# A change to a kernel

A Trainium2 kernel in raw Bass. Each change is traced through the code before it is run; then its result is given, and at the end why.

## The inputs

The reference program's inputs, by name, type and shape:

~~~text
x: float32 [8, 100, 512]
ctx_2048: float32 [8, 361, 512]
mask_BxSxS2_ff0: float32 [8, 100, 361]
L0_xattn_decay: float32 []
L0_xattn_W_in: float32 [512, 512]
L0_xattn_b_in: float32 [512]
L0_xattn_W_out: float32 [512, 512]
L0_xattn_b_out: float32 [512]
L0_xattn_gamma: float32 [512]
L0_xattn_beta: float32 [512]
L0_ffn_w1: float32 [2048, 512]
L0_ffn_w2: float32 [512, 2048]
L0_ffn_gamma: float32 [512]
L1_xattn_wq: float32 [512, 512]
L1_xattn_bq: float32 [512]
L1_xattn_wk: float32 [512, 512]
L1_xattn_bk: float32 [512]
L1_xattn_wv: float32 [512, 512]
L1_xattn_bv: float32 [512]
L1_xattn_wo: float32 [512, 512]
L1_xattn_bo: float32 [512]
L1_ffn_gate_w: float32 [8, 512]
L1_ffn_gate_b: float32 [8]
L1_ffn_bias: float32 [8]
L1_ffn_w1: float32 [8, 352, 512]
L1_ffn_b1: float32 [8, 352]
L1_ffn_w2: float32 [8, 512, 352]
L1_ffn_b2: float32 [8, 512]
~~~

## The kernel

This version passes the check below. Parts that the changes do not touch are left out, as marked.

~~~python
from contextlib import ExitStack
import concourse.bass as bass
from concourse import mybir
ALU = mybir.AluOpType
ACT = mybir.ActivationFunctionType
AX = mybir.AxisListType
F32 = mybir.dt.float32
F32R = mybir.dt.float32r
BF16 = mybir.dt.bfloat16
FP8 = mybir.dt.float8e4
I32 = mybir.dt.int32
B, S, D = 8, 100, 512
T = 361
P = 128
KC = D // P
NT = 3
TC = -(-T // NT)
TP = 364
# ... lines 19 to 21 left out
FF = 2048
FC = FF // P
NW = 4
# ... lines 25 to 31 left out
MAGIC = 1.5 * 2.0 ** 23
QMAX = 127.0
def block_kernel(nc, x, ctxT, mask, decay, win, b_in, wout, b_out, gamma0, beta0, w1, w2, gammaf,
                 wq, bq, wk, bk, wv, bv, wo, bo, gate_w, gate_b, gate_bias, ew1, eb1, ew2, out):
    with ExitStack() as whole:
# ... lines 37 to 39 left out
        def sem(name):
            if name not in sems:
                sems[name] = whole.enter_context(nc.semaphore(name))
            return sems[name]
# ... lines 44 to 47 left out
        def after(count):
            return count + 1
# ... lines 50 to 53 left out
        CT = sb(whole, "CT", [P, B, KC * TP])
        VS = sb(whole, "VS", [P, B * NT * VW])
        XR = sb(whole, "XR", [P, B, D])
        ident = sb(whole, "ident", [P, P])
        identb = sb(whole, "identb", [P, P], BF16)
        ones = sb(whole, "ones", [P, P])
        before = sb(whole, "before", [P, P])
        zeros = sb(whole, "zeros", [P, P])
        cols = sb(whole, "cols", [P, 48])
        ps = whole.enter_context(nc.psum_tensor("ps", [P, 8, 512], F32))
        def vs(b):
            return VS[:, bass.ds(b * (NT * VW), NT * VW)]
        a = ExitStack()
        wkH, wkL = sb(a, "wkH", [P, KC, D], F32R), sb(a, "wkL", [P, KC, D], F32R)
        wvH, wvL = sb(a, "wvH", [P, KC, D], F32R), sb(a, "wvL", [P, KC, D], F32R)
        cxH, cxL = sb(a, "cxH", [P, KC, TP], F32R), sb(a, "cxL", [P, KC, TP], F32R)
        w1s = sb(a, "w1s", [P, KC * D])
        w2s = sb(a, "w2s", [P, KC * D])
        w1q = w1s[:].bitcast(FP8)
        w2q = w2s[:].bitcast(FP8)
        h = sb(a, "h", [P, FF])
        hq = sb(a, "hq", [P, FF], BF16)
        hqT = sb(a, "hqT", [P, FC, S], BF16)
        xq, y, xb = sb(a, "xq", [P, D]), sb(a, "y", [P, D]), sb(a, "xb", [P, D])
        xqb = sb(a, "xqb", [P, D], BF16)
        xqT = sb(a, "xqT", [P, KC, S], BF16)
        summB = sb(a, "summB", [P, D])
        gamma0B, beta0B, gammafB = sb(a, "gamma0B", [P, D]), sb(a, "beta0B", [P, D]), sb(a, "gammafB", [P, D])
        kvw, xm = sb(a, "kvw", [P, KC, B]), sb(a, "xm", [P, KC, B])
        biases = sb(a, "biases", [P, 3, KC])
        st6 = sb(a, "st6", [P, 6])
        mv = sb(a, "mv", [P, 2])
# ... lines 86 to 88 left out
        tk = sb(a, "tk", [P, 24])
        asum = sb(a, "asum", [P, 2, NW])
        wsc = sb(a, "wsc", [P, 2, 4])
        cw, krow = h[:, 0:TP], h[:, TP:2 * TP]
        junk = [h[:, (2 + i) * TP:(2 + i) * TP + T] for i in range(3)]
        summ, boutB = xq[0:B, :], y[0:B, :]
        a.close()
        def stage(i):
            at = 2 * NT * VW + (i % NW) * WP
# ... lines 98 to 103 left out
        KH = sb(bb, "KH", [P, KC, TP], F32R)
        qH, qL = sb(bb, "qH", [P, KC, S], F32R), sb(bb, "qL", [P, KC, S], F32R)
        K3 = sb(bb, "K3", [3 * HD, HEADS, TP], F32R)
        q3 = sb(bb, "q3", [3 * HD, HEADS, S], F32R)
        maskS = sb(bb, "maskS", [P, 2, T + 1])
        sN = sb(bb, "sN", [P, 2, TP])
        pE = sb(bb, "pE", [P, 2, NT * TC + 1])
        pT = sb(bb, "pT", [P, 2, NT, S])
# ... lines 112 to 115 left out
        g2 = sb(bb, "g2", [P, D])
# ... lines 117 to 121 left out
        t1 = sb(bb, "qt", [P, KC, S])
# ... lines 123 to 151 left out
        picked = sb(cc, "picked", [P, 2, B, D])
        cc.close()
        C_MAGIC, C_NMAGIC, C_HALF, C_DEC, C_K, C_SUM = 0, 1, 2, 3, 4, 5
        C_EXP = 6
        def batches(eng, body):
            body(0, 0, 0, True, False)
            with eng.Fori(0, B // 2 - 1) as it:
# ... lines 159 to 164 stand in the diff
                body(it * 2 + 1, 1, it)
                body(it * 2 + 2, 0, it + 1)
            for s in range(NBLK + 1 - peeled, NBLK + 1):
                body(s, s % 2, s // 2)
        def started(s):
            return not isinstance(s, int) or s > 0
        def within(s, ahead):
# ... lines 172 to 175 left out
        def chain(eng, name, per):
            class Chain:
                def turn(self, t):
                    self.base, self.k = t * per, 0
                def __call__(self, ins, by_itself=False):
                    self.k += 1
                    ins.then_inc(sem(name), 1)
                    if by_itself:
                        alone(eng, (name, self.base + self.k))
                    else:
                        eng.wait_ge(sem(name), self.base + self.k)
                def end(self):
                    assert self.k == per, (name, self.k)
            return Chain()
# ... lines 190 to 196 left out
        def turn_done(eng, name, b, r):
            for q in range(2):
                eng.wait_ge(sem(f"{name}{q}"), after(b * 8 + 2 * r + 2))
        def stacked(eng, b):
            for r in range(HPC):
                eng.wait_ge(sem(f"kq_in{r}"), (b + 1) * 96)
        def alone(eng, *waits):
            for name, v in waits:
                eng.wait_ge(sem(name), v)
            eng.sem_inc(sem("gone_on"), 1)
        block = whole.enter_context(nc.Block())
        @block.sync
        def _(sp):
            sp.dma_start(cols[:, C_DEC:C_DEC + 1], decay.partition_broadcast(P)).then_inc(sem("biases_in"), 16)
            sp.dma_start(biases[:, 0, :], b_in).then_inc(sem("biases_in"), 16)
            sp.dma_start(biases[:, 1, :], bk).then_inc(sem("biases_in"), 16)
            sp.dma_start(CT[:, 0, :], ctxT[0]).then_inc(sem("ctx_in0"), 16)
            sp.dma_start(stage(0), wk).then_inc(sem("stage_in0"), 16)
            sp.dma_start(stage(1), wv).then_inc(sem("stage_in1"), 16)
            for c in range(2):
# ... lines 217 to 227 stand in the diff
                sp.dma_start(t[0:S, :], src.partition_broadcast(S)).then_inc(sem("vec_in"), 16)
            for c in range(NW):
                sp.wait_ge(sem("ternary"), c + 1)
                sp.dma_start(stage(2 + c), w2[c]).then_inc(sem(f"stage_in{(2 + c) % NW}"), 16)
            sp.wait_ge(sem("consts"), 1)
            for i in range(NBLK // 4):
                sp.dma_start(slots_in[i * 4 * P:(i + 1) * 4 * P].rearrange("(p r) (q c) -> p (r q) c", r=4, c=P),
                             zeros[:].unsqueeze(1).to_broadcast([P, 4 * D // P, P])).then_inc(sem("slots_zero"), 16)
            sp.wait_ge(sem("summ_ready"), 1)
            sp.dma_start(summ_dram, summ).then_inc(sem("scratch_out"), 16)
            sp.wait_ge(sem("scratch_out"), 16)
            with sp.Fori(0, B) as b:
                sp.wait_ge(sem("summ_used"), after(b))
                sp.dma_start(summB[0:S], summ_dram[b].partition_broadcast(S)).then_inc(sem("summ_in"), 16)
# ... lines 242 to 245 left out
            for t, src in ((bvB, bv), (boB, bo)):
                sp.dma_start(t[0:S, :], src.partition_broadcast(S)).then_inc(sem("bvo_in"), 16)
# ... lines 248 to 251 left out
            sp.dma_start(swoB[0:S, :], swo_dram.partition_broadcast(S)).then_inc(sem("bvo_in"), 16)
            for j in range(2):
                sp.dma_start(maskS[0:S, j, 0:T], mask[j]).then_inc(sem(f"mask_in{j}"), 16)
            def expert_loads(b, j, more):
                stacked(sp, b)
                sp.dma_start(CT[:, b, 0:KC * EH], ew1[b]).then_inc(sem("experts_in"), 16)
# ... lines 258 to 266 left out
            def stack_batch(b, first):
                low = CT[:, b, :].bitcast(F32R).rearrange("p (k t) -> p k t", k=KC)
# ... lines 269 to 280 left out
            with sp.Fori(0, B // 2 - 1) as it:
# ... lines 282 to 288 left out
            sp.dma_start(gbB[0:S, 0, :], gate_b.partition_broadcast(S)).then_inc(sem("c_in"), 16)
            sp.dma_start(gbB[0:S, 1, :], gate_bias.partition_broadcast(S)).then_inc(sem("c_in"), 16)
            sp.dma_start(b1B[:], eb1.partition_broadcast(P)).then_inc(sem("c_in"), 16)
# ... lines 292 to 307 left out
            for b in range(B):
                sp.wait_ge(sem("combined"), b + 1)
                sp.dma_start(out[b], XR[0:S, b, :]).then_inc(sem("out"), 16)
            sp.wait_ge(sem("out"), 16 * B)
        @block.gpsimd
        def _(g):
# ... lines 314 to 322 left out
            step(g.memset(ones[:], 1.0))
            step(g.memset(zeros[:], 0.0))
            g.memset(cols[:, C_MAGIC:C_MAGIC + 1], MAGIC)
            g.memset(cols[:, C_NMAGIC:C_NMAGIC + 1], -MAGIC)
            g.memset(cols[:, C_HALF:C_HALF + 1], -0.5).then_inc(sem("consts"), 1)
            g.wait_ge(sem("consts"), 1)
            def rsqrt(dst, src, tmp, eps, tag, count, width=1):
                g.tensor_scalar(tmp, src, eps, None, ALU.add).then_inc(sem(tag + "_t"), 1)
                g.wait_ge(sem(tag + "_t"), count)
                half = cols[0:S, C_HALF:C_HALF + 1]
                half = half if width == 1 else half.to_broadcast([S, width])
# ... lines 334 to 346 stand in the diff
                alone(g, ("mvA", b * 2 + 2))
                rsqrt(tk[0:S, 3:4], mv[0:S, 1:2], tk[0:S, 2:3], LN_EPS, "rsA", b * 3 + 2).then_inc(sem("rsF"), 1)
                alone(g, ("rsF", b + 1))
                g.tensor_scalar(tk[0:S, 4:5], mv[0:S, 1:2], tk[0:S, 3:4], tk[0:S, 3:4], ALU.mult, ALU.mult)\
                 .then_inc(sem("msF"), 1)
                alone(g, ("msF", b + 1))
# ... lines 353 to 365 stand in the diff
            g.wait_ge(sem("a_done"), 4)
            for i in range(2):
                g.memset(pE[0:S, i, T:NT * TC + 1], 0.0).then_inc(sem("pool_setup"), 1)
            def low_keys(b):
                g.wait_ge(sem("kH"), b + 1)
                g.tensor_tensor(CT[:, b, :].bitcast(F32R), CT[:, b, :],
                                KH[:].rearrange("p k t -> p (k t)").bitcast(F32), ALU.subtract)\
                 .then_inc(sem("kL"), 1)
            def rstd_b(b):
                alone(g, ("mvB", b + 1))
                rsqrt(tb[0:S, 1:2], mvb[0:S, 1:2], tb[0:S, 0:1], LN_EPS, "rsB_t", b + 1).then_inc(sem("rsB"), 1)
            def with_bo(b):
                g.wait_ge(sem("x3"), after(b))
                g.tensor_tensor(xbo[0:S], XR[0:S, b, :], boB[0:S], ALU.add).then_inc(sem("xbo"), 1)
            def body(b, j, u, first, last):
                if not first:
                    with_bo(b - 1)
                if not last:
                    rstd_b(b + 1)
                    low_keys(b + 1)
# ... lines 386 to 388 left out
            batches(g, body)
# ... lines 390 to 416 left out
        def _(act):
            act.wait_ge(sem("biases_in"), 48)
            act.activation(cols[:, C_EXP:C_EXP + 1], cols[:, C_DEC:C_DEC + 1], ACT.Exp, scale=-1.0)\
               .then_inc(sem("decay_exp"), 1)
            act.wait_ge(sem("stage_in0"), 16)
            act.copy(wkH[:].rearrange("p k n -> p (k n)"), stage(0)).then_inc(sem("wkvH"), 1)
# ... lines 423 to 428 stand in the diff
                    act.wait_ge(sem(f"stage_in{slot}"), 16 * (w + 1 + (slot < 2)))
                    if w + c:
# ... lines 431 to 453 stand in the diff
                for m in range(4):
# ... lines 455 to 465 stand in the diff
            for w in range(2):
                for j in range(KC):
                    act.activation(wst[:, w, j, :], wst[:, w, j, :], ACT.Identity, bias=cols[:, C_MAGIC:C_MAGIC + 1],
                                   scale=wsm[:, 2, w, j:j + 1]).then_inc(sem("wq_round"), 1)
            for i in range(0, 8, 2):
                act.wait_ge(sem("wq_t"), i + 1)
                act.copy(wqT[:, i // KC, i % KC, :], ps[:, i, 0:D // 2].bitcast(BF16)).then_inc(sem("wqT_act"), 1)
            def high_keys(b, first):
                if not first:
                    stacked(act, b - 1)
                act.copy(KH[:].rearrange("p k t -> p (k t)"), CT[:, b, :]).then_inc(sem("kH"), 1)
            def turned_x(b):
                act.wait_ge(sem("xq2_t"), b + 1)
                act.copy(xq2T[:].rearrange("p k s -> p (k s)"), ps[:, 7, 0:KC * S // 2].bitcast(BF16))\
                   .then_inc(sem("xq2T"), 1)
            def turned_o(b):
                act.wait_ge(sem("oq_t"), b + 1)
                act.copy(oQT[:].rearrange("p k s -> p (k s)"), ps[:, 7, 0:KC * S // 2].bitcast(BF16))\
                   .then_inc(sem("oQT"), 1)
            def body(b, j, u, first, last):
                for h_ in range(HEADS + (TURN if last else 0)):
                    if h_ < HEADS:
                        r, n = h_ % 2, b * 8 + h_ // 2
                        act.wait_ge(sem(f"masked{r}"), after(n + 1))
                        act.wait_ge(sem(f"p_turned{r}"), after(n))
                        act.activation(pE[0:S, r, 0:T], sN[0:S, r, 0:T], ACT.Exp, scale=-1.0,
                                       bias=nmx[0:S, h_:h_ + 1]).then_inc(sem(f"exp{r}"), 1)
                    at_turn = behind(b, h_ - TURN, first)
                    if at_turn:
                        bt, ht = at_turn
                        r, n = ht % 2, bt * 8 + ht // 2
                        act.wait_ge(sem(f"p_turned{r}"), after(n + 1))
                        act.wait_ge(sem(f"pv{r}"), after(n))
                        act.copy(pT[0:TC, r].rearrange("p c s -> p (c s)"), ps[0:TC, 2 + r, 0:NT * S])\
                           .then_inc(sem(f"p_copied{r}"), 1)
                    if h_ == 5 and not last:
                        high_keys(b + 1, False)
                    if h_ == 6 and not last:
                        turned_x(b + 1)
                    if h_ == 10 and not first:
                        turned_o(b - 1)
# ... lines 507 to 509 left out
            batches(act, body)
            turned_o(B - 1)
            act.wait_ge(sem("oQT"), after(B))
            act.copy(cols[:, 21:22], cols[:, 1:2]).then_inc(sem("b_done"), 1)
            act.wait_ge(sem("b_done"), 4)
            for b in range(B):
                act.wait_ge(sem("z_t"), b + 1)
                act.copy(zT[:, b % 2].rearrange("p k s -> p (k s)"), ps[:, b % 2, 0:KC * S]).then_inc(sem("zT"), 1)
            act.wait_ge(sem("gap"), 1)
            act.activation(gate[0:S, 1], gate[0:S, 0], ACT.Exp).then_inc(sem("gap_exp"), 1)
            def step(s, j, u):
                if started(s):
                    act.wait_ge(sem("h_turned"), s)
                    act.copy(hTe[0:EC, 1 - j].rearrange("p c s -> p (c s)"), ps[0:EC, 5 - j, 0:3 * P])\
# ... lines 524 to 527 left out
                if started(s):
                    act.wait_ge(sem("y_mm"), s)
                    act.wait_ge(sem(f"y_out{1 - j}"), after((u + j - 1) * 16))
                    act.copy(yb[:, 1 - j], ps[:, 7 - j, :]).then_inc(sem("y_copied"), 1)
            act.wait_ge(sem("c_setup"), 6)
            blocks(act, step)
        @block.tensor
        def _(pe):
# ... lines 536 to 541 stand in the diff
                for k in range(KC):
# ... lines 543 to 596 stand in the diff
                for half in range(2):
                    for k in range(8):
# ... lines 599 to 609 stand in the diff
            for i in range(8):
                w, k = divmod(i, KC)
                pe.wait_ge(sem("wq_b"), (w + 1) * KC)
                for j in range(KC):
                    mm = pe.transpose(ps[:, i, j * P // 2:(j + 1) * P // 2].bitcast(BF16),
                                      wstb[:, w, j, k * P:(k + 1) * P], identb[:, :])
                mm.then_inc(sem("wq_t"), 1)
# ... lines 617 to 623 left out
            def queries(b):
                pe.wait_ge(sem("xq2T"), b + 1)
                pe.transpose(ps[:, 6, KC * S:(KC + 1) * S], tb[0:S, 4:5].to_broadcast([S, P]), ident[0:S, 0:S])
# ... lines 627 to 636 left out
            def body(b, j, u, first, last):
                for h_ in range(HEADS + (MIX if last else 0)):
                    if h_ < HEADS:
# ... lines 640 to 643 left out
                        pe.matmul(ps[0:S, r, 0:TP], q3[:, hd, :], K3[:, hd, :], start=True, stop=True)\
                          .then_inc(sem(f"score{r}"), 1)
                    at_turn = behind(b, h_ - TURN, first)
                    if at_turn and at_turn[1] < HEADS:
# ... lines 648 to 651 left out
                        for c in range(NT):
                            mm = pe.transpose(ps[0:TC, 2 + r, c * S:(c + 1) * S], pE[0:S, r, c * TC:(c + 1) * TC],
# ... lines 654 to 656 left out
                    if at_mix:
# ... lines 658 to 662 left out
                        for c in range(NT):
                            at = c * VW + hd * (HD + 1)
                            mm = pe.matmul(ps[0:S, 4 + hd // 8, hd % 8 * (HD + 1):(hd % 8 + 1) * (HD + 1)],
                                           pT[0:TC, r, c, :], vs(bm)[0:TC, at:at + HD + 1],
                                           start=(c == 0), stop=(c == NT - 1))
                        mm.then_inc(sem(f"pv{r}"), 1)
                    if h_ == 5 and not last:
# ... lines 670 to 673 left out
                    if h_ == 7 and not last:
# ... lines 675 to 677 left out
                    if h_ == 9 and not first:
                        if not last:
# ... lines 680 to 682 left out
                    if h_ == 11 and not first:
                        if not last:
# ... lines 685 to 689 left out
            batches(pe, body)
# ... lines 691 to 694 left out
            pe.matmul(ps[:, 0, 0:1], ones[:, :], ones[:, 0:1], start=True, stop=True).then_inc(sem("b_done"), 1)
# ... lines 696 to 714 left out
            for d in range(1, B):
                pe.matmul(ps[0:S, 3, d * E:B * E], ones[0:S, 0:S], both[:, 0:(B - d) * E],
                          start=False, stop=(d == B - 1))
            for b in range(B):
                mm = pe.matmul(ps[:, 4, 0:E], ones[0:S, :], both[:, b * E:(b + 1) * E], start=(b == 0), stop=(b == B - 1))
# ... lines 720 to 725 left out
            def step(s, j, u):
                if within(s, 0):
                    e = block_expert(mybir.EngineType.PE, s)
                    pe.wait_ge(sem("xT"), s + 1)
                    for k in range(KC):
                        mm = pe.matmul(ps[:, 2 + j, 0:EH], xT[:, j, k, :], CT[:, e, k * EH:(k + 1) * EH],
# ... lines 732 to 751 left out
        def _(dve):
            ch = once = chain(dve, "dve_once", 0)
            ch.turn(0)
            ch(dve.memset(krow, 1.0))
            dve.wait_ge(sem("decay_exp"), 1)
            ch(dve.tensor_scalar(cols[:, C_K:C_K + 1], cols[:, C_EXP:C_EXP + 1], 1.0, None, ALU.add))
            ch(dve.reciprocal(cols[:, C_K + 2:C_K + 3], cols[:, C_K:C_K + 1]))
            ch(dve.tensor_scalar(y[:, 0:T], krow[:, 0:T], cols[:, C_K + 2:C_K + 3], None, ALU.mult))
            ch(dve.tensor_tensor_scan(out=xq[:, T - 1::-1], data0=y[:, 0:T], data1=krow[:, 0:T],
                                      initial=0.0, op0=ALU.mult, op1=ALU.add))
            ch(dve.tensor_scalar(cw[:, 0:T], xq[:, 0:T], 1.0 / T, None, ALU.mult))
            ch(dve.tensor_reduce(cols[:, C_SUM:C_SUM + 1], cw[:, 0:T], AX.X, ALU.add))
            dve.wait_ge(sem("biases_in"), 48)
            ch(dve.tensor_scalar(biases[:, 2, :], biases[:, 0, :], cols[:, C_SUM:C_SUM + 1], None, ALU.mult))
            for i, (hi, lo) in enumerate(((wkH, wkL), (wvH, wvL))):
                dve.wait_ge(sem("wkvH"), i + 1)
                dve.tensor_tensor(lo[:].rearrange("p k n -> p (k n)"), stage(i),
                                  hi[:].rearrange("p k n -> p (k n)").bitcast(F32), ALU.subtract)\
                   .then_inc(sem("wkvL"), 1)
            for b in range(B):
                dve.wait_ge(sem(f"ctx_in{b}"), 16)
                for k in range(KC):
                    i = b * KC + k
                    if i >= 3:
                        dve.wait_ge(sem("kvw"), i - 2)
# ... lines 777 to 791 stand in the diff
                dst = (w1q, w2q)[w]
                for c in range(NW):
                    dve.wait_ge(sem("w_round"), NW * w + c + 1)
# ... lines 795 to 842 stand in the diff
                for m in range(4):
                    dve.wait_ge(sem("gelu"), after(b * 4 + m + 1))
                    ins = dve.tensor_reduce(tk[0:S, 14 + m:15 + m], h[0:S, m * 512:(m + 1) * 512], AX.X, ALU.max,
                                            apply_absolute_value=True)
                ch(ins)
                ch(dve.tensor_reduce(tk[0:S, 18:19], tk[0:S, 14:18], AX.X, ALU.max))
                ch(dve.tensor_scalar(tk[0:S, 19:20], tk[0:S, 18:19], 1e-5, None, ALU.max))
                ch(dve.reciprocal(tk[0:S, 20:21], tk[0:S, 19:20]))
                ch(dve.tensor_scalar(tk[0:S, 21:22], tk[0:S, 20:21], QMAX, None, ALU.mult))
                dve.tensor_scalar(h[0:S, FF // 2:], h[0:S, FF // 2:], tk[0:S, 21:22], MAGIC, ALU.mult, ALU.add)\
                   .then_inc(sem("h_round"), 1)
                ch(dve.tensor_scalar(h[0:S, 0:FF // 2], h[0:S, 0:FF // 2], tk[0:S, 21:22], MAGIC, ALU.mult, ALU.add))
                dve.wait_ge(sem("t2"), after(b * 2))
                dve.tensor_scalar(hq[0:S, 0:FF // 2], h[0:S, 0:FF // 2], MAGIC, None, ALU.subtract)\
                   .then_inc(sem("hq0"), 1)
                for c in range(NT):
                    dve.wait_ge(sem("v_mm"), after(b * NT + c + 1))
# ... lines 860 to 873 stand in the diff
            ch = once
            dve.wait_ge(sem("wqo_in"), 48)
            for w in range(2):
                for j in range(KC):
                    ins = dve.tensor_reduce(wsm[:, 0, w, j:j + 1], wst[:, w, j, :], AX.X, ALU.max,
                                            apply_absolute_value=True)
            ch(ins)
            dve.tensor_scalar(wsm[:, 1], wsm[:, 0], 1.0 / QMAX, 1e-8, ALU.mult, ALU.max).then_inc(sem("wscale"), 1)
            dve.wait_ge(sem("wscale"), 1)
            dve.reciprocal(wsm[:, 2], wsm[:, 1]).then_inc(sem("wscale"), 1)
            dve.wait_ge(sem("wqo_in"), 48)
            inv = float(HD) ** -0.5
            for m in range(KC):
                dve.tensor_scalar(swqB[:, m, :], ones[:, 0:S], wsm[:, 1, 0, m:m + 1], inv, ALU.mult, ALU.mult)
                ch(dve.tensor_scalar(bqB[:, m, :], ones[:, 0:S], bqS[:, m:m + 1], inv, ALU.mult, ALU.mult))
            for i in range(8):
                dve.wait_ge(sem("wq_round"), i + 1)
                dve.tensor_scalar(wstb[:, i // KC, i % KC, :], wst[:, i // KC, i % KC, :], MAGIC, None, ALU.subtract)\
# ... lines 892 to 896 left out
            chp, chf = chain(dve, "dve_prep", 11), chain(dve, "dve_finish", 7)
            def row_scale(ch, rows, am, scale, inv_):
                ch(dve.tensor_reduce(am, rows, AX.X, ALU.max, apply_absolute_value=True))
                ch(dve.tensor_scalar(scale, am, 1.0 / QMAX, 1e-8, ALU.mult, ALU.max))
                ch(dve.reciprocal(inv_, scale))
            def prep_stats(b):
                chp.turn(b)
                chp(dve.bn_stats(st6b[0:S], XR[0:S, b, :]), True)
                dve.bn_aggr(mvb[0:S], st6b[0:S]).then_inc(sem("mvB"), 1)
            def prep_norm(b):
                dve.wait_ge(sem("rsB"), b + 1)
                chp(dve.tensor_scalar(g2[0:S], XR[0:S, b, :], mvb[0:S, 0:1], tb[0:S, 1:2], ALU.subtract, ALU.mult))
            def prep_scale(b):
                row_scale(chp, g2[0:S], tb[0:S, 3:4], tb[0:S, 4:5], tb[0:S, 5:6])
            def prep_round(b):
                chp(dve.tensor_scalar(g2[0:S], g2[0:S], tb[0:S, 5:6], MAGIC, ALU.mult, ALU.add))
                dve.tensor_scalar(xq2b[0:S], g2[0:S], MAGIC, None, ALU.subtract).then_inc(sem("xq2b"), 1)
            def prep_rescale(b):
                dve.wait_ge(sem("q_mm"), b + 1)
                chp(dve.tensor_copy(sxB[:], ps[:, 6, KC * S:(KC + 1) * S]))
                chp(dve.tensor_tensor(t1[:], ps[:, 6, 0:KC * S].rearrange("p (k s) -> p k s", k=KC),
                                      sxB[:].unsqueeze(1).to_broadcast([P, KC, S]), ALU.mult))
            def prep_bias(b):
                chp(dve.tensor_tensor(t1[:], t1[:], swqB[:], ALU.mult))
                chp(dve.tensor_tensor(t1[:], t1[:], bqB[:], ALU.add))
            def prep_split(b, first):
                if not first:
                    stacked(dve, b - 1)
                chp(dve.tensor_copy(qH[:], t1[:]))
                dve.tensor_tensor(qL[:], t1[:], qH[:].bitcast(F32), ALU.subtract).then_inc(sem("q_ready"), 1)
                chp.end()
            def finish1(b):
                chf.turn(b)
# ... lines 930 to 932 left out
                chf(dve.reciprocal(rinv[0:S].rearrange("p (g h) -> p g h", g=2), o[:, :, :, HD]))
                dve.tensor_tensor(oN[0:S].rearrange("p (g h w) -> p g h w", g=2, h=8), o[:, :, :, 0:HD],
                                  rinv[0:S].rearrange("p (g h) -> p g h", g=2).unsqueeze(3)
                                  .to_broadcast([S, 2, 8, HD]), ALU.mult).then_inc(sem("o_norm"), 1)
            def finish2(b):
                dve.wait_ge(sem("o_norm"), after(b + 1))
                chf(dve.tensor_tensor(oN[0:S], oN[0:S], bvB[0:S], ALU.add))
            def finish3(b):
                row_scale(chf, oN[0:S], tb[0:S, 6:7], tb[0:S, 7:8], tb[0:S, 8:9])
            def finish4(b):
                chf(dve.tensor_scalar(oN[0:S], oN[0:S], tb[0:S, 8:9], MAGIC, ALU.mult, ALU.add))
                dve.tensor_scalar(oQb[0:S], oN[0:S], MAGIC, None, ALU.subtract).then_inc(sem("oQb"), 1)
            def finish5(b):
# ... lines 946 to 948 left out
                chf.end()
                dve.wait_ge(sem("xbo"), b + 1)
                dve.tensor_tensor(XR[0:S, b, :], y2[0:S], xbo[0:S], ALU.add).then_inc(sem("x3"), 1)
            def body(b, j, u, first, last):
                dve.wait_ge(sem(f"mask_in{j}"), 16 * u + 16)
                for h_ in range(HEADS + 1):
                    if h_ < HEADS:
                        r, n = h_ % 2, b * 8 + h_ // 2
                        alone(dve, (f"score{r}", after(n + 1)), (f"exp{r}", after(n)))
                        dve.tensor_tensor_reduce(out=sN[0:S, r, 0:T], in0=ps[0:S, r, 0:T], in1=maskS[0:S, j, 0:T],
                                                 scale=-1.0, scalar=3.4e38, op0=ALU.add, op1=ALU.min,
                                                 accum_out=nmx[0:S, h_:h_ + 1]).then_inc(sem(f"masked{r}"), 1)
                    if not first and h_ in finish_at:
                        finish_at[h_](b - 1)
                    if not last and h_ in prep_at:
                        prep_at[h_](b + 1)
                dve.tensor_copy(cols[:, 24:25], cols[:, 0:1]).then_inc(sem("mask_used"), 1)
# ... lines 966 to 975 left out
            batches(dve, body)
            for step in finish_at.values():
# ... lines 978 to 984 left out
            for b in range(B):
                ch(dve.bn_stats(st6c[0:S, b, :], XR[0:S, b, :]))
                dve.bn_aggr(mvc[0:S, b, :], st6c[0:S, b, :]).then_inc(sem("mv_all"), 1)
            dve.wait_ge(sem("rs_all"), 2)
            for b in range(B):
                dve.tensor_scalar(z[0:S, b], XR[0:S, b, :], mvc[0:S, b, 0:1], rsc[0:S, 1, b:b + 1],
                                  ALU.subtract, ALU.mult).then_inc(sem("z"), 1)
# ... lines 992 to 1010 left out
            dve.tensor_tensor(hot[0:S, 2], hot[0:S, 0], hot[0:S, 1], ALU.add).then_inc(sem("hot"), 1)
            dve.tensor_tensor(gate[0:S, 0], best[0:S, 1], best[0:S, 0], ALU.subtract).then_inc(sem("gap"), 1)
# ... lines 1013 to 1038 left out
            def step(s, j, u):
                if within(s, 0):
                    e = block_expert(mybir.EngineType.DVE, s)
                    alone(dve, ("h_mm", s + 1))
                    dve.tensor_tensor(hb[:, j], ps[:, 2 + j, 0:EH], b1B[:, e, :], ALU.add).then_inc(sem("h_biased"), 1)
# ... lines 1044 to 1108 left out
~~~

## The check

Each version is built for the chip and then run in the instruction-level simulator with its race detector on. The run must end, and the outputs must be finite and agree with the reference within bounds. A version can fail by a data race, a semaphore race, a deadlock, NaN or inf, wrong values, a read of memory that it has not written, or a refusal by the build. The simulator fills memory that was never written with NaN and refuses most reads of bytes that still belong to an earlier tile.

## Change 1, to the kernel above

~~~diff
--- before.py
+++ after.py
@@ -159,6 +159,10 @@
                 body(it * 2 + 1, 1, it, False, False)
                 body(it * 2 + 2, 0, it + 1, False, False)
             body(B - 1, 1, B // 2 - 1, False, True)
+        def passes(eng, body):
+            with eng.Fori(0, B - 1) as b:
+                body(b, False)
+            body(B - 1, True)
         def blocks(eng, body, peeled=2):
             body(0, 0, 0)
             with eng.Fori(0, (NBLK - peeled) // 2) as it:
@@ -217,12 +221,12 @@
                 sp.dma_start(stage(2 + c), w1[c]).then_inc(sem(f"stage_in{2 + c}"), 16)
             for b in range(1, B):
                 sp.dma_start(CT[:, b, :], ctxT[b]).then_inc(sem(f"ctx_in{b}"), 16)
+            sp.dma_start(w1s[:], win).then_inc(sem("win_in"), 16)
+            sp.dma_start(w2s[:], wout).then_inc(sem("win_in"), 16)
+            sp.dma_start(boutB, b_out.partition_broadcast(B)).then_inc(sem("win_in"), 16)
             for c in range(2, NW):
                 sp.wait_ge(sem("wkvL"), c - 1)
                 sp.dma_start(stage(2 + c), w1[c]).then_inc(sem(f"stage_in{c - 2}"), 16)
-            sp.dma_start(w1s[:], win).then_inc(sem("win_in"), 16)
-            sp.dma_start(w2s[:], wout).then_inc(sem("win_in"), 16)
-            sp.dma_start(boutB, b_out.partition_broadcast(B)).then_inc(sem("win_in"), 16)
             sp.dma_start(XR[0:S], x).then_inc(sem("vec_in"), 16)
             for t, src in ((gamma0B, gamma0), (beta0B, beta0), (gammafB, gammaf)):
                 sp.dma_start(t[0:S, :], src.partition_broadcast(S)).then_inc(sem("vec_in"), 16)
@@ -334,13 +338,8 @@
                 return g.tensor_tensor(dst, tmp, half, ALU.pow)
             g.wait_ge(sem("mv_all"), B)
             rsqrt(rs0[0:S, :], mv0[0:S, :, 1], rs0[0:S, :], LN_EPS, "rs_all", 1, B).then_inc(sem("rs_all"), 1)
-            with g.Fori(0, B) as b:
-                g.wait_ge(sem("cxH"), b + 1)
-                g.tensor_tensor(cxL[:].rearrange("p k t -> p (k t)"), CT[:, b, :],
-                                cxH[:].rearrange("p k t -> p (k t)").bitcast(F32), ALU.subtract)\
-                 .then_inc(sem("cxL"), 1)
+            def norms(b):
                 g.wait_ge(sem("x1"), after(b))
-                g.wait_ge(sem("vec_in"), 64)
                 g.tensor_tensor(xb[0:S], XR[0:S, b, :], beta0B[0:S], ALU.add).then_inc(sem("xb"), 1)
                 alone(g, ("mvA", b * 2 + 1))
                 rsqrt(tk[0:S, 1:2], mv[0:S, 1:2], tk[0:S, 0:1], LN_EPS, "rsA", b * 3 + 1).then_inc(sem("rsA"), 1)
@@ -353,13 +352,19 @@
                 rsqrt(tk[0:S, 6:7], tk[0:S, 4:5], tk[0:S, 5:6], RMS_EPS, "rsA", b * 3 + 3).then_inc(sem("rms"), 1)
                 alone(g, ("rms", b + 1))
                 g.tensor_tensor(tk[0:S, 7:8], tk[0:S, 3:4], tk[0:S, 6:7], ALU.mult).then_inc(sem("uscale"), 1)
+            def body(b, last):
+                alone(g, ("h_round", b + 1), ("t2", after(b * 2)))
+                g.tensor_scalar(hq[0:S, FF // 2:], h[0:S, FF // 2:], -MAGIC, 1.0, ALU.add, ALU.mult)\
+                 .then_inc(sem("hq1"), 1)
                 g.wait_ge(sem("v_copied"), after((b + 1) * NT))
                 g.tensor_copy(vs(b)[0:TC, :].rearrange("p (c h w) -> p c h w", c=NT, h=HEADS)[:, :, :, HD],
                               ones[0:TC, 0:NT * HEADS].rearrange("p (c h) -> p c h", c=NT))\
                  .then_inc(sem("v_ones"), 1)
-                alone(g, ("h_round", b + 1), ("t2", after(b * 2)))
-                g.tensor_scalar(hq[0:S, FF // 2:], h[0:S, FF // 2:], -MAGIC, 1.0, ALU.add, ALU.mult)\
-                 .then_inc(sem("hq1"), 1)
+                if not last:
+                    norms(b + 1)
+            g.wait_ge(sem("vec_in"), 64)
+            norms(0)
+            passes(g, body)
             g.wait_ge(sem("hq1"), after(B))
             g.wait_ge(sem("v_ones"), B)
             g.tensor_copy(cols[:, 20:21], cols[:, 0:1]).then_inc(sem("a_done"), 1)
@@ -423,6 +428,8 @@
             act.wait_ge(sem("stage_in1"), 16)
             act.copy(wvH[:].rearrange("p k n -> p (k n)"), stage(1)).then_inc(sem("wkvH"), 1)
             act.wait_ge(sem("consts"), 1)
+            def high_context(b):
+                act.copy(cxH[:].rearrange("p k t -> p (k t)"), CT[:, b, :]).then_inc(sem("cxH"), 1)
             for w in range(2):
                 for c in range(NW):
                     slot = (2 + c) % NW
@@ -431,23 +438,23 @@
                         act.wait_ge(sem("abs_sum"), NW * w + c)
                     act.activation(hq[:, 0:WP], stage(slot), ACT.Abs, accum_out=asum[:, w, c:c + 1])\
                        .then_inc(sem("abs_sum"), 1)
+                if w == 1:
+                    for b in range(B):
+                        act.wait_ge(sem(f"ctx_in{b}"), 16)
+                    high_context(0)
                 act.wait_ge(sem("w_scale"), w + 1)
                 for c in range(NW):
                     act.activation(stage(2 + c), stage(2 + c), ACT.Identity, bias=cols[:, C_MAGIC:C_MAGIC + 1],
                                    scale=wsc[:, w, 2:3]).then_inc(sem("w_round"), 1)
-            for b in range(B):
-                act.wait_ge(sem(f"ctx_in{b}"), 16)
-            with act.Fori(0, B) as b:
-                alone(act, ("v_mm", after(b * NT)))
-                act.copy(cxH[:].rearrange("p k t -> p (k t)"), CT[:, b, :]).then_inc(sem("cxH"), 1)
+            def body(b, last):
                 for m in range(KC):
+                    if m == KC - 1:
+                        act.wait_ge(sem("t1"), after(b + 1))
+                        act.copy(xqT[:].rearrange("p k s -> p (k s)"), ps[:, 6, 0:KC * S // 2].bitcast(BF16))\
+                           .then_inc(sem("xqT"), 1)
                     alone(act, ("k_mm", b * KC + m + 1))
                     act.activation(CT[:, b, m * TP:(m + 1) * TP], ps[:, m % 2, 0:TP], ACT.Identity,
                                    bias=biases[:, 1, m:m + 1]).then_inc(sem("k_copied"), 1)
-                act.wait_ge(sem("t1"), after(b + 1))
-                act.wait_ge(sem("g1"), after(b * 4))
-                act.copy(xqT[:].rearrange("p k s -> p (k s)"), ps[:, 6, 0:KC * S // 2].bitcast(BF16))\
-                   .then_inc(sem("xqT"), 1)
                 act.wait_ge(sem("dq1"), b + 1)
                 act.wait_ge(sem("hq0"), after(b))
                 act.wait_ge(sem("hq1"), after(b))
@@ -455,11 +462,15 @@
                     act.wait_ge(sem("g1"), after(b * 4 + m + 1))
                     act.activation(h[0:S, m * 512:(m + 1) * 512], ps[0:S, 2 + m, :], ACT.Gelu,
                                    scale=tk[0:S, 12:13]).then_inc(sem("gelu"), 1)
-                act.wait_ge(sem("t2"), after(b * 2 + 1))
-                act.wait_ge(sem("g2"), after(b))
-                act.copy(hqT[:, 0:8, :].rearrange("p k s -> p (k s)"), ps[:, 6, 0:4 * S].bitcast(BF16))\
-                   .then_inc(sem("hqT0"), 1)
-            act.wait_ge(sem("hqT0"), after(B))
+                for half in range(2):
+                    act.wait_ge(sem("t2"), after(b * 2 + 1 + half))
+                    act.copy(hqT[:, half * 8:half * 8 + 8, :].rearrange("p k s -> p (k s)"),
+                             ps[:, 6 + half, 0:4 * S].bitcast(BF16)).then_inc(sem("hqT0"), 1)
+                if not last:
+                    alone(act, ("v_mm", after((b + 1) * NT)))
+                    high_context(b + 1)
+            passes(act, body)
+            act.wait_ge(sem("hqT0"), after(2 * B))
             act.copy(cols[:, 21:22], cols[:, 0:1]).then_inc(sem("a_done"), 1)
             act.wait_ge(sem("a_done"), 4)
             act.wait_ge(sem("wscale"), 2)
@@ -536,6 +547,10 @@
             for name in credited:
                 pe.sem_inc(sem(name), 1)
             pe.wait_ge(sem("consts"), 1)
+            def weight_total(w):
+                pe.wait_ge(sem("abs_sum"), NW * (w + 1))
+                pe.matmul(ps[:, 5, w * NW:(w + 1) * NW], ones[:, :], asum[:, w, :], start=True, stop=True)\
+                  .then_inc(sem("pe_once"), 1)
             pe.wait_ge(sem("kvw"), KC * B)
             pe.wait_ge(sem("win_in"), 48)
             for m in range(KC):
@@ -543,54 +558,57 @@
                     mm = pe.matmul(ps[:, 7, m * B:(m + 1) * B], w1s[:, k * D + m * P:k * D + (m + 1) * P], kvw[:, k, :],
                                    start=(k == 0), stop=(k == KC - 1))
             mm.then_inc(sem("pe_once"), 1)
+            weight_total(0)
             pe.wait_ge(sem("xm"), 1)
             for k in range(KC):
                 mm = pe.matmul(ps[0:B, 6, :], xm[:, k, :], w2s[:, k * D:(k + 1) * D], start=(k == 0), stop=(k == KC - 1))
             mm.then_inc(sem("pe_once"), 1)
-            for w in range(2):
-                pe.wait_ge(sem("abs_sum"), NW * (w + 1))
-                pe.matmul(ps[:, 5, 0:NW], ones[:, :], asum[:, w, :], start=True, stop=True).then_inc(sem("pe_once"), 1)
-            pe.wait_ge(sem("w_scale"), 2)
+            weight_total(1)
             pe.wait_ge(sem("summ_ready"), 1)
             pe.wait_ge(sem("wkvL"), 2)
-            with pe.Fori(0, B) as b:
+            def keys(b, m):
+                if m < 2:
+                    pe.wait_ge(sem("v_copied"), after(b * NT))
+                else:
+                    pe.wait_ge(sem("k_copied"), after(b * KC + m - 1))
+                n = 0
+                for wt, cx in ((wkH, cxH), (wkL, cxH), (wkH, cxL)):
+                    for k in range(KC):
+                        mm = pe.matmul(ps[:, m % 2, 0:TP], wt[:, k, m * P:(m + 1) * P], cx[:, k, :],
+                                       start=(n == 0), stop=(n == 3 * KC - 1))
+                        n += 1
+                mm.then_inc(sem("k_mm"), 1)
+            def values(b, c):
+                if c < 2:
+                    pe.wait_ge(sem("k_copied"), after(b * KC + c + 3))
+                else:
+                    pe.wait_ge(sem("v_copied"), after(b * NT + 1))
+                n = 0
+                for cx, wt in ((cxH, wvH), (cxH, wvL), (cxL, wvH)):
+                    for k in range(KC):
+                        mm = pe.matmul(ps[0:TC, c % 2, :], cx[:, k, c * TC:(c + 1) * TC], wt[:, k, :],
+                                       start=(n == 0), stop=(n == 3 * KC - 1))
+                        n += 1
+                mm.then_inc(sem("v_mm"), 1)
+            def body(b, last):
                 pe.wait_ge(sem("cxL"), b + 1)
-                for m in range(KC):
-                    if m < 2:
-                        pe.wait_ge(sem("v_copied"), after(b * NT))
-                    else:
-                        pe.wait_ge(sem("k_copied"), after(b * KC + m - 1))
-                    n = 0
-                    for wt, cx in ((wkH, cxH), (wkH, cxL), (wkL, cxH)):
-                        for k in range(KC):
-                            mm = pe.matmul(ps[:, m % 2, 0:TP], wt[:, k, m * P:(m + 1) * P], cx[:, k, :],
-                                           start=(n == 0), stop=(n == 3 * KC - 1))
-                            n += 1
-                    mm.then_inc(sem("k_mm"), 1)
+                for m in range(KC - 1):
+                    keys(b, m)
                 pe.wait_ge(sem("xqb"), b + 1)
-                pe.wait_ge(sem("hqT0"), after(b))
+                pe.wait_ge(sem("hqT0"), after(b * 2))
                 for k in range(KC):
                     mm = pe.transpose(ps[:, 6, k * S // 2:(k + 1) * S // 2].bitcast(BF16), xqb[0:S, k * P:(k + 1) * P],
                                       identb[0:S, 0:S])
                 mm.then_inc(sem("t1"), 1)
+                keys(b, KC - 1)
                 alone(pe, ("xqT", b + 1), ("ternary", NW), ("gelu", after(b * 4)))
                 for m in range(4):
                     for k in range(KC):
                         mm = pe.matmul(ps[0:S, 2 + m, :], xqT[:, k, :], w1q[:, k * FF + m * 512:k * FF + (m + 1) * 512],
                                        start=(k == 0), stop=(k == KC - 1))
                     mm.then_inc(sem("g1"), 1)
-                for c in range(NT):
-                    if c < 2:
-                        pe.wait_ge(sem("k_copied"), after(b * KC + c + 3))
-                    else:
-                        pe.wait_ge(sem("v_copied"), after(b * NT + 1))
-                    n = 0
-                    for cx, wt in ((cxH, wvH), (cxH, wvL), (cxL, wvH)):
-                        for k in range(KC):
-                            mm = pe.matmul(ps[0:TC, c % 2, :], cx[:, k, c * TC:(c + 1) * TC], wt[:, k, :],
-                                           start=(n == 0), stop=(n == 3 * KC - 1))
-                            n += 1
-                    mm.then_inc(sem("v_mm"), 1)
+                values(b, 0)
+                values(b, 1)
                 pe.wait_ge(sem("hq0"), after(b + 1))
                 pe.wait_ge(sem("hq1"), after(b + 1))
                 pe.wait_ge(sem("x2"), after(b))
@@ -599,11 +617,13 @@
                         mm = pe.transpose(ps[:, 6 + half, k * S // 2:(k + 1) * S // 2].bitcast(BF16),
                                           hq[0:S, (half * 8 + k) * P:(half * 8 + k + 1) * P], identb[0:S, 0:S])
                     mm.then_inc(sem("t2"), 1)
-                alone(pe, ("hqT0", after(b + 1)), ("hqT1", b + 1), ("ternary", 2 * NW))
+                values(b, 2)
+                alone(pe, ("hqT0", after(b * 2 + 2)), ("ternary", 2 * NW))
                 for k in range(FC):
                     mm = pe.matmul(ps[0:S, 7, :], hqT[:, k, :], w2q[:, k * D:(k + 1) * D],
                                    start=(k == 0), stop=(k == FC - 1))
                 mm.then_inc(sem("g2"), 1)
+            passes(pe, body)
             pe.wait_ge(sem("x2"), after(B))
             pe.matmul(ps[:, 0, 0:1], ones[:, :], ones[:, 0:1], start=True, stop=True).then_inc(sem("a_done"), 1)
             pe.wait_ge(sem("a_done"), 4)
@@ -777,15 +797,9 @@
                     dve.tensor_tensor_reduce(out=junk[i % 3], in0=CT[:, b, k * TP:k * TP + T], in1=cw[:, 0:T],
                                              scale=1.0, scalar=0.0, op0=ALU.mult, op1=ALU.add,
                                              accum_out=kvw[:, k, b:b + 1]).then_inc(sem("kvw"), 1)
-            dve.wait_ge(sem("pe_once"), 1)
-            dve.tensor_tensor(xm[:], ps[:, 7, 0:KC * B].rearrange("p (k b) -> p k b", k=KC),
-                              biases[:, 2, :].unsqueeze(2).to_broadcast([P, KC, B]), ALU.add).then_inc(sem("xm"), 1)
-            dve.wait_ge(sem("pe_once"), 2)
-            dve.wait_ge(sem("win_in"), 48)
-            dve.tensor_tensor(summ, ps[0:B, 6, :], boutB, ALU.add).then_inc(sem("summ_ready"), 1)
             def w_scale(w):
-                dve.wait_ge(sem("pe_once"), w + 3)
-                ch(dve.tensor_reduce(wsc[:, w, 0:1], ps[:, 5, 0:NW], AX.X, ALU.add))
+                dve.wait_ge(sem("pe_once"), 2 * w + 2)
+                ch(dve.tensor_reduce(wsc[:, w, 0:1], ps[:, 5, w * NW:(w + 1) * NW], AX.X, ALU.add))
                 ch(dve.tensor_scalar(wsc[:, w, 1:2], wsc[:, w, 0:1], 1.0 / (D * FF), 1e-5, ALU.mult, ALU.max))
                 dve.reciprocal(wsc[:, w, 2:3], wsc[:, w, 1:2]).then_inc(sem("w_scale"), 1)
             def ternary(w):
@@ -795,48 +809,65 @@
                     ch(dve.tensor_scalar(stage(2 + c), stage(2 + c), MAGIC - 1.0, MAGIC + 1.0, ALU.max, ALU.min))
                     dve.tensor_scalar(dst[:, c * WP:(c + 1) * WP], stage(2 + c), MAGIC, None, ALU.subtract,
                                       saturate=False).then_inc(sem("ternary"), 1)
+            dve.wait_ge(sem("pe_once"), 1)
+            dve.tensor_tensor(xm[:], ps[:, 7, 0:KC * B].rearrange("p (k b) -> p k b", k=KC),
+                              biases[:, 2, :].unsqueeze(2).to_broadcast([P, KC, B]), ALU.add).then_inc(sem("xm"), 1)
             w_scale(0)
             ternary(0)
-            w_scale(1)
-            ternary(1)
-            dve.wait_ge(sem("w_scale"), 2)
             dve.wait_ge(sem("vec_in"), 64)
             for b in range(B):
                 ch(dve.bn_stats(st0[0:S, b, :], XR[0:S, b, :]))
                 dve.bn_aggr(mv0[0:S, b, :], st0[0:S, b, :]).then_inc(sem("mv_all"), 1)
+            dve.wait_ge(sem("pe_once"), 3)
+            dve.wait_ge(sem("win_in"), 48)
+            dve.tensor_tensor(summ, ps[0:B, 6, :], boutB, ALU.add).then_inc(sem("summ_ready"), 1)
+            def low_context(b):
+                dve.wait_ge(sem("cxH"), b + 1)
+                dve.tensor_tensor(cxL[:].rearrange("p k t -> p (k t)"), CT[:, b, :],
+                                  cxH[:].rearrange("p k t -> p (k t)").bitcast(F32), ALU.subtract)\
+                   .then_inc(sem("cxL"), 1)
+            low_context(0)
+            w_scale(1)
+            ternary(1)
+            dve.wait_ge(sem("w_scale"), 2)
             dve.wait_ge(sem("rs_all"), 1)
-            dve.wait_ge(sem("vec_in"), 64)
-            ch = chain(dve, "dve_a", 16)
-            with dve.Fori(0, B) as b:
-                ch.turn(b)
+            chr_, ch = chain(dve, "dve_rows", 8), chain(dve, "dve_a", 7)
+            def rows(b):
+                chr_.turn(b)
                 xr = XR[0:S, b, :]
                 dve.wait_ge(sem("summ_in"), 16 * b + 16)
                 dve.scalar_tensor_tensor(out=y[0:S], in0=xr, scalar=rs0[0:S, bass.ds(b, 1)], in1=summB[0:S],
                                          op0=ALU.mult, op1=ALU.add).then_inc(sem("summ_used"), 1)
                 dve.wait_ge(sem("summ_used"), after(b + 1))
-                ch(dve.bn_stats(st6[0:S], y[0:S]), True)
+                chr_(dve.bn_stats(st6[0:S], y[0:S]), True)
                 dve.bn_aggr(mv[0:S], st6[0:S]).then_inc(sem("mvA"), 1)
                 dve.wait_ge(sem("mvA"), b * 2 + 1)
-                ch(dve.scalar_tensor_tensor(out=xq[0:S], in0=y[0:S], scalar=mv[0:S, 0:1], in1=gamma0B[0:S],
-                                            op0=ALU.subtract, op1=ALU.mult))
+                chr_(dve.scalar_tensor_tensor(out=xq[0:S], in0=y[0:S], scalar=mv[0:S, 0:1], in1=gamma0B[0:S],
+                                              op0=ALU.subtract, op1=ALU.mult))
                 dve.wait_ge(sem("rsA"), b + 1)
                 dve.wait_ge(sem("xb"), b + 1)
                 dve.scalar_tensor_tensor(out=xr, in0=xq[0:S], scalar=tk[0:S, 1:2], in1=xb[0:S],
                                          op0=ALU.mult, op1=ALU.add).then_inc(sem("x1"), 1)
                 alone(dve, ("x1", after(b + 1)))
-                ch(dve.bn_stats(st6[0:S], xr), True)
+                chr_(dve.bn_stats(st6[0:S], xr), True)
                 dve.bn_aggr(mv[0:S], st6[0:S]).then_inc(sem("mvA"), 1)
                 dve.wait_ge(sem("mvA"), b * 2 + 2)
-                ch(dve.scalar_tensor_tensor(out=y[0:S], in0=xr, scalar=mv[0:S, 0:1], in1=gammafB[0:S],
-                                            op0=ALU.subtract, op1=ALU.mult))
-                ch(dve.tensor_reduce(tk[0:S, 8:9], y[0:S], AX.X, ALU.max, apply_absolute_value=True))
+                chr_(dve.scalar_tensor_tensor(out=y[0:S], in0=xr, scalar=mv[0:S, 0:1], in1=gammafB[0:S],
+                                              op0=ALU.subtract, op1=ALU.mult))
+                chr_(dve.tensor_reduce(tk[0:S, 8:9], y[0:S], AX.X, ALU.max, apply_absolute_value=True))
                 dve.wait_ge(sem("uscale"), b + 1)
-                ch(dve.tensor_scalar(tk[0:S, 9:10], tk[0:S, 8:9], tk[0:S, 7:8], 1e-5, ALU.mult, ALU.max))
-                ch(dve.reciprocal(tk[0:S, 10:11], tk[0:S, 9:10]))
-                ch(dve.tensor_scalar(tk[0:S, 11:12], tk[0:S, 10:11], tk[0:S, 7:8], QMAX, ALU.mult, ALU.mult))
-                ch(dve.tensor_scalar(xq[0:S], y[0:S], tk[0:S, 11:12], MAGIC, ALU.mult, ALU.add))
+                dve.tensor_scalar(tk[0:S, 9:10], tk[0:S, 8:9], tk[0:S, 7:8], 1e-5, ALU.mult, ALU.max)\
+                   .then_inc(sem("u_max"), 1)
+                dve.wait_ge(sem("u_max"), b + 1)
+                chr_(dve.reciprocal(tk[0:S, 10:11], tk[0:S, 9:10]))
+                chr_(dve.tensor_scalar(tk[0:S, 11:12], tk[0:S, 10:11], tk[0:S, 7:8], QMAX, ALU.mult, ALU.mult))
+                chr_(dve.tensor_scalar(xq[0:S], y[0:S], tk[0:S, 11:12], MAGIC, ALU.mult, ALU.add))
                 dve.wait_ge(sem("t1"), after(b))
                 dve.tensor_scalar(xqb[0:S], xq[0:S], MAGIC, None, ALU.subtract).then_inc(sem("xqb"), 1)
+                chr_.end()
+            def body(b, last):
+                ch.turn(b)
+                xr = XR[0:S, b, :]
                 dve.wait_ge(sem("gelu"), after(b * 4))
                 dve.tensor_scalar(tk[0:S, 12:13], tk[0:S, 9:10], wsc[0:S, 0, 1:2], 1.0 / QMAX, ALU.mult, ALU.mult)\
                    .then_inc(sem("dq1"), 1)
@@ -860,14 +891,17 @@
                     dve.tensor_copy(vs(b)[0:TC, c * VW:(c + 1) * VW].rearrange("p (h w) -> p h w", h=HEADS)[:, :, 0:HD],
                                     ps[0:TC, c % 2, :].rearrange("p (h w) -> p h w", h=HEADS))\
                        .then_inc(sem("v_copied"), 1)
-                dve.wait_ge(sem("t2"), after(b * 2 + 2))
-                dve.tensor_copy(hqT[:, 8:16, :].rearrange("p k s -> p (k s)"), ps[:, 7, 0:4 * S].bitcast(BF16))\
-                   .then_inc(sem("hqT1"), 1)
+                if not last:
+                    low_context(b + 1)
                 ch(dve.tensor_scalar(tk[0:S, 22:23], tk[0:S, 19:20], wsc[0:S, 1, 1:2], 1.0 / QMAX, ALU.mult, ALU.mult))
+                if not last:
+                    rows(b + 1)
                 dve.wait_ge(sem("g2"), after(b + 1))
                 dve.scalar_tensor_tensor(out=xr, in0=ps[0:S, 7, :], scalar=tk[0:S, 22:23], in1=xr,
                                          op0=ALU.mult, op1=ALU.add).then_inc(sem("x2"), 1)
                 ch.end()
+            rows(0)
+            passes(dve, body)
             dve.wait_ge(sem("x2"), after(B))
             dve.tensor_copy(cols[:, 22:23], cols[:, 0:1]).then_inc(sem("a_done"), 1)
             dve.wait_ge(sem("a_done"), 4)
~~~

### Trace

1. The diff, hunk by hunk.
 - `passes` adds a loop over b = 0..6 plus a peeled b = 7.
 - sync: three `win_in` loads (w1s, w2s, `boutB`) move above the loop that waits on `wkvL`.
 - gpsimd: cxL work removed; `norms(b)` split out; hq1 now precedes v_ones.
 - ACT: `high_context`, an early cxH(0), xqT moved between key copies, both halves of hqT copied here (`hqT0` counts two per pass).
 - PE: `weight_total` writes bank 5 at columns w*4; keys and values reordered; `hqT1` is gone.
 - DVE: xm, w_scale, ternary, statistics and summ reordered; `low_context` and `rows(b+1)` added; chains of 8 and 7; new semaphore `u_max`.

2. sync hunk: which bytes do the moved loads write? `w1s` and `w2s` are buffers of their own; the printed accesses before that are none. `boutB` comes from `summ, boutB = xq[0:B, :], y[0:B, :]`, so the third load writes partitions 0..7, columns 0..511 of `y`.

3. Who else touches `y` at the start? DVE's first chain has `ch(dve.tensor_scalar(y[:, 0:T], krow[:, 0:T], ...))`, which writes partitions 0..127, columns 0..360, and then `tensor_tensor_scan(... data0=y[:, 0:T] ...)`, which reads them. The overlap with the load is partitions 0..7, columns 0..360.

4. What ordered them before? The load followed `sp.wait_ge(sem("wkvL"), c - 1)` for c = 2 and 3, so `wkvL` was at least 2. DVE increments `wkvL` only after the whole `ch` chain, each link of which waits on `dve_once`. The scan's read was therefore complete when the load was issued.

5. What orders them now? Sync's queue up to the load is: cols, biases (twice), CT[0], stage(0), stage(1), w1 chunks 0 and 1, CT[1..7], win, wout, b_out. Every one is a `dma_start`, and the printed run holds no `wait_ge`. Line 217 and its successors are visible in the hunk, so there is no room for a hidden wait there. From the other side, does DVE wait for the load before writing `y`? Its waits up to the scan are `decay_exp` and its own `dve_once`. `decay_exp` depends on `biases_in` reaching 48, which covers only the first three loads. Its first `win_in` wait in the new order stands before `summ`, long after the scan.

6. Could queue order help, since seven large CT loads and two weight loads come first? The Trainium skill states that DMAs on one issuing engine do not complete in FIFO order, and that the completion semaphore is the ordering an author has. DVE is a separate instruction stream anyway. The load is likely late in time, yet no edge places it after the scan or before the write. This is an unordered DMA write against a DVE write and read of the same SBUF bytes.

7. The other half of the pair, `summ` in `xq[0:B]`: its writer stays on DVE, after the first chain reads the scan result from `xq` with waits, and sync stores it after `summ_ready`. Nothing there loses an edge.

8. Bank 5: can `weight_total(1)` write while DVE's `w_scale(0)` reads? It waits for `abs_sum` = 8. ACT's w = 1 Abs passes need `stage_in` loads of w2, which sync issues after `ternary` reaches c + 1; `ternary(0)` follows the `w_scale(0)` read. The `ternary` wait settles it. pe_once counts are 1 xm product, 2 total(0), 3 summ product, 4 total(1), and the waits 1, 2, 3, 4 match.

9. Weights overwritten in place: w1q shares bytes with w1s. DVE writes it after `pe_once` 1, when the win product has been read. w2q is written after `pe_once` 4, past the wout product. Both hold.

10. Does the startup deadlock? DVE waits `vec_in` 64 after `ternary(0)`; sync issues those loads before its `ternary` waits. Sync then waits `summ_ready`, which needs `pe_once` 3, and PE reaches that after xm. ACT's cxH(0) follows all `ctx_in`. No cycle appears in these lines.

11. Pass b = 0: PE does keys 0..2, transposes x, then key 3. ACT copies keys 0..2, then xqT after `t1`, then key 3; key 3 needs `k_copied` at after(2), that is two copies, which precede xqT. Values 0 and 1 need after(3) and after(4), matching banks 0 and 1. Value 2 needs after(1) of `v_copied`, which DVE reaches once value 0 is made; hq0 precedes that DVE wait, and hq1 no longer waits on `v_copied`. The pass proceeds.

12. hqT lost its `g2` wait on ACT. Does the copy overwrite what pass b-1's g2 still reads? PE's t2 follows `x2` at after(b), and x2 of b-1 follows g2 of b-1; ACT waits t2. Middle pass b = 3 gives hqT0 at after(8) for g2, counting two copies per pass. Sound.

13. Prefetch: `high_context(b+1)` waits v_mm at after((b+1)*3), so all reads of cxH and cxL are done; `low_context` waits on that cxH. `rows(b+1)` needs x1/xb/rsA from `norms(b+1)`, which gpsimd runs after v_ones of b, whose `v_copied` precedes it on DVE. The last pass skips both, with rows 0..7 each run once. Chain links count 8 in `rows`: bn_stats, xq, bn_stats, y, reduce, reciprocal, scale, round, which fits. Some links of `dve_a` lie between hunks and in the printed body: reduce, reduce, max, reciprocal, scale, the rounding of `h[0:S, 0:FF // 2]` and the tk 22 product, seven in all.

14. Weighing: the loops trace through, but step 5 leaves the b_out load into `y[0:B]` with no order against DVE's write and scan read of `y[:, 0:T]`. It is met at the very start and holds on every schedule as a missing edge; wrong bias values would be only a consequence on some timings. The forecast is a data race.

Verdict before the run: it fails with a data race (chance of passing: 5 in 100).

### Result

The version failed with a data race.

~~~text
RaceCondition: Single-core race (core 0)
WRITE(y) without proper synchronization with prior op READ(y) which is DVE instruction #5, but this WRITE is only synchronized with DVE instructions through #0. The current op is SDMA packets on HWDGE queue of SP (qSPDynamicHW) engines 0,1,2,3,4,5,6,7 (#17 on engine 0).
Prior Instruction I-3962 : DVE TensorScalarPtr wait:S[dve_once]>=4 out=[dt.float32@xq_set+360:[[512, 128], [-1, 361]]] in=[dt.float32@y_set:[[512, 128], [1, 361]], 0, dt.float32@h_set+364:[[2048, 128], [1, 361]]] op0=AluOpType.mult reverse0=False op1=AluOpType.add reverse1=False apply_transpose=False is_tensor_scalar_addr=False is_scalar_tensor_tensor=True is_tensor_tensor_scan=True negate_second_output=False  update:S[dve_once]++1
Current Instruction I-69 :  SP DMACopy out=[dt.float32@y_set:[[512, 8], [1, 512]]] in=[dt.float32@in_b_out_set:[[0, 8], [1, 512]]] queue=qSPDynamicHW mode=Copy oob_is_err=True cce_op=AluOpType.bypass single_packet=False ant_dge_precooked=True  update:S[win_in]+=16
  Fil
~~~

## Trying a fix

Step 5 found it: the SP DMACopy I-69 from `in_b_out` writes `y` unordered with DVE #5, the scan I-3962 that reads `y`; SP knows DVE only through #0. The `boutB` load alone must again follow both `wkvL` waits; `win` and `wout` may stay early.

~~~diff
--- before.py
+++ after.py
@@ -224,8 +224,8 @@
             sp.dma_start(w1s[:], win).then_inc(sem("win_in"), 16)
             sp.dma_start(w2s[:], wout).then_inc(sem("win_in"), 16)
-            sp.dma_start(boutB, b_out.partition_broadcast(B)).then_inc(sem("win_in"), 16)
             for c in range(2, NW):
                 sp.wait_ge(sem("wkvL"), c - 1)
                 sp.dma_start(stage(2 + c), w1[c]).then_inc(sem(f"stage_in{c - 2}"), 16)
+            sp.dma_start(boutB, b_out.partition_broadcast(B)).then_inc(sem("win_in"), 16)
             sp.dma_start(XR[0:S], x).then_inc(sem("vec_in"), 16)
             for t, src in ((gamma0B, gamma0), (beta0B, beta0), (gammafB, gammaf)):
~~~

DVE reaches `wkvL` 2 only after waiting for the scan, so the moved load has an edge after both accesses of `y`. `win_in` still totals 48, and neither `wkvL` increment needs it, so no wait cycle is added. The first race may have hidden a later fault in the reordered passes, but the bank, `pe_once`, `hqT0` and prefetch orders hold in the printed lines. Chance of passing: 85 in 100.

The patched version passed the check.

The run confirms that the restored order suffices for the check; the patched version was not run on a chip. The patch cures the fault and keeps the other reordering. The try asks for more than the race needs when it says that the load must follow both waits. DVE makes its first `wkvL` increment after it has waited for the scan, so a place after the first wait would order the load too. PE's `pe.wait_ge(sem("win_in"), 48)` counts the `boutB` load, so the first product again waits for a load issued behind both waits. That product also waits for `kvw`, which DVE increments only after both `wkvL` increments. A semaphore of its own for `boutB`, awaited at `summ`, would therefore take away only its wait for the load.

## Why change 1 failed

Only a semaphore wait joins sync's stream to DVE's. The rule comes from the code, and the Trainium skill's page "DMA: Bandwidth & Descriptors" adds that completion is not FIFO per issuing engine. Before the change, the load stood behind both waits on `wkvL`, either of which protected `y`.

On a chip nothing would order the load against the scan either. The context and weight loads queued ahead may make it land late, but that is luck; wrong values on a chip are not run.

The trace in hindsight. The forecast before the change was run was right, by the true cause. Steps 3 to 6 decided it: the shared bytes of `boutB` and `y`, the lost wait, and the absence of any other edge.

The `pe_once` order 1 to 4 in step 8, the two `hqT0` counts per pass in step 12, and the 8 and 7 chain links in step 13 recount correctly.

Step 13 is false in one point: `x1` does not come from `norms(b+1)`. DVE's own `rows` increments it and `norms` waits on it; `xb` and `rsA` do come from `norms`. The DVE lines that step 11 relies on, `hq0` and then the `v_mm` wait, are printed in the kernel between the hunks, in the order it gives.

The patched version keeps the rest of the change and passes as a whole, so the check found no fault in what steps 8 to 13 traced, though no run tested those hunks one by one.

To carry over. When a DMA is moved ahead of a semaphore wait, resolve each destination through its aliases and ask which earlier accesses of those bytes only that wait had ordered.
